# A change to a kernel

A Trainium2 kernel in Tile. Each change is traced through the code before it is run; then its result is given, and at the end why.

## The inputs

The reference program's inputs, by name, type and shape:

~~~text
x: float32 [32, 64, 256]
cond_1024: float32 [32, 256]
L0_cond_W: float32 [256, 512]
L0_cond_b: float32 [256]
L0_cond_alpha: float32 [256]
L0_ffn_W_A: float32 [8, 64, 256]
L0_ffn_W_B: float32 [8, 512, 64]
L0_ffn_W_up: float32 [8, 512, 256]
L0_ffn_W_down: float32 [8, 256, 512]
L1_cond_Wx: float32 [256, 256]
L1_cond_Wh: float32 [256, 256]
L1_cond_b: float32 [256]
L1_ffn_w1: float32 [1024, 256]
L1_ffn_w2: float32 [256, 1024]
~~~

## The kernel

This version passes the check below. Parts that the changes do not touch are left out, as marked.

~~~python
from contextlib import ExitStack
import concourse.bass as bass
import concourse.tile as tile
from concourse import mybir
from concourse._compat import with_exitstack
from concourse.masks import make_identity
F32 = mybir.dt.float32
BF = mybir.dt.bfloat16
I32 = mybir.dt.int32
U32 = mybir.dt.uint32
AF = mybir.ActivationFunctionType
ALU = mybir.AluOpType
AX = mybir.AxisListType
PSUM = bass.MemoryType.PSUM
DRAM = bass.MemoryType.DRAM
SP = mybir.EngineType.SP
P = 128
B, T, D = 32, 64, 256
KC = D // P
TB = 256
NB = B * T // TB
NS = TB // B
TT = TB // P
# ... lines 24 to 42 stand in the diff
HID = 1024
HC = HID // P
EPS = 1e-5
MAGIC = 1.5 * 2.0**23
@with_exitstack
def two_layer_kernel(
    ctx: ExitStack,
    tc: tile.TileContext,
    x_tok: bass.AP,
    x_t: bass.AP,
# ... lines 53 to 66 left out
):
    nc = tc.nc
    const = ctx.enter_context(tc.tile_pool(name="const", bufs=1))
    keep = ctx.enter_context(tc.tile_pool(name="keep", bufs=1))
    blk = ctx.enter_context(tc.tile_pool(name="blk", bufs=3))
    work = ctx.enter_context(tc.tile_pool(name="work", bufs=3))
    small = ctx.enter_context(tc.tile_pool(name="small", bufs=4))
    wts_p = ctx.enter_context(tc.tile_pool(name="wts_p", bufs=WB))
    dram = ctx.enter_context(tc.tile_pool(name="dram", bufs=1, space=DRAM))
    ps_s = ctx.enter_context(tc.tile_pool(name="ps_s", bufs=2, space=PSUM))
    ps_g = ctx.enter_context(tc.tile_pool(name="ps_g", bufs=1, space=PSUM))
    ps_u = ctx.enter_context(tc.tile_pool(name="ps_u", bufs=1, space=PSUM))
    ps_m = ctx.enter_context(tc.tile_pool(name="ps_m", bufs=3, space=PSUM))
    def load(ap, tag, eng=None):
        t = const.tile(list(ap.shape), F32, tag=tag, name=tag)
        (eng or nc.sync).dma_start(out=t, in_=ap)
        return t
    def load_bias(ap, tag):
# ... lines 85 to 113 stand in the diff
    nc.gpsimd.affine_select(
        out=before_f, in_=ones[:, 0:P], pattern=[[1, P]], compare_op=ALU.is_gt,
        fill=0.0, base=0, channel_multiplier=-1,
    )
    before = const.tile([P, P], BF, tag="before", name="before")
    nc.vector.tensor_copy(before, before_f)
    half = const.tile([P, TT, 2], F32, tag="half", name="half")
# ... lines 121 to 157 stand in the diff
        for i in range(3):
            rows = slice(32 * i, 32 * (i + 1))
            nc.vector.tensor_copy(part, t)
            nc.vector.tensor_copy(out3[rows, :], part[rows, :])
# ... lines 162 to 169 stand in the diff
    nc.gpsimd.memset(magic, MAGIC)
    leak1 = const.tile([P, KC], F32, tag="leak1", name="leak1")
# ... lines 172 to 184 stand in the diff
            nc.sync.dma_start(
                out=w_ab[par::2, h * R : (h + 1) * R, 0:WBC].rearrange("q r f -> r q f"),
                in_=w_b[par * R : (par + 1) * R, :, h * WBC : (h + 1) * WBC],
            )
    for kc in range(KC):
        for h in range(2):
            c0 = WBC + kc * P + h * R
            nc.sync.dma_start(
# ... lines 193 to 204 stand in the diff
                nc.tensor.matmul(
# ... lines 206 to 212 stand in the diff
            for kc in range(KC):
                for j in range(G):
                    f = c * P + j * GW
                    nc.tensor.matmul(
                        pst[j * GW : (j + 1) * GW, c, s], w[:, kc, f : f + GW], hp[:, kc, :],
                        start=False, stop=(kc == KC - 1), skip_group_check=True,
                    )
# ... lines 220 to 226 stand in the diff
        s = slice(t * B, (t + 1) * B)
        if t:
            hp = hs[k][:, :, (t - 1) * B : t * B]
        else:
            hp = hs[k - 1][:, :, TB - B : TB] if k else condT
        v = small.tile([P, KC, B], F32, tag="v", name="v")
        nc.vector.tensor_tensor(v, hp, leak, ALU.mult)
        recur(ps1[k], wc, hp, t)
        g = small.tile([P, KC, B], F32, tag="g", name="g")
        nc.scalar.activation(g, ps1[k][:, :, s], AF.Sigmoid)
        gz = small.tile([P, KC, B], F32, tag="gz", name="gz")
        nc.vector.tensor_tensor(gz, g, xT[k][:, :, s], ALU.mult)
        pre = small.tile([P, KC, B], F32, tag="pre", name="pre")
        nc.vector.tensor_tensor(pre, gz, v, ALU.add)
        nc.scalar.activation(hs[k][:, :, s], pre, AF.Tanh)
# ... lines 242 to 275 stand in the diff
            bestf.unsqueeze(2).to_broadcast([P, TT * 2, E]), ALU.is_equal,
        )
# ... lines 278 to 292 stand in the diff
            for u in range(tt):
                nc.tensor.matmul(pr[:, tt, :], ones_b, both[:, u, :], start=False, stop=False)
            nc.tensor.matmul(pr[:, tt, :], before, both[:, tt, :], start=False, stop=True)
        for tt in range(TT):
            nc.vector.tensor_tensor(taken, taken, both[:, tt, :], ALU.add)
        row = small.tile([P, TT, E], F32, tag="row", name="row")
        nc.vector.tensor_tensor(row, pr, ebase.unsqueeze(1).to_broadcast([P, TT, E]), ALU.add)
        mine = small.tile([P, TT * 2, E], F32, tag="mine", name="mine")
        mine4 = mine.rearrange("p (t i) e -> p t i e", t=TT)
        for i in range(2):
            nc.vector.tensor_tensor(mine4[:, :, i, :], sel4[:, :, i, :], row, ALU.mult)
        slot = small.tile([P, TT * 2], I32, tag="slot", name="slot")
        slot_f = small.tile([P, TT * 2], F32, tag="slot_f", name="slot_f")
# ... lines 306 to 316 stand in the diff
            out=xg_rows[:, :],
            out_offset=bass.IndirectOffsetOnAxis(ap=slot, axis=0),
            in_=rows, in_offset=None, bounds_check=E * REG - 1, oob_is_err=True,
        )
        for _, other in scatters + [(k, z) for z in spare]:
            tc.declare_no_dep(s.ins, other.ins, reason="rows of their own")
        for k0, other in fetches:
# ... lines 324 to 330 stand in the diff
            return
# ... lines 332 to 388 stand in the diff
    wab, wue, wde, xg, xgT, ghT, aT, ys = {}, {}, {}, {}, {}, {}, {}, {}
# ... lines 390 to 400 stand in the diff
        f = nc.sync.dma_start(out=xg[i], in_=xg_rows[bass.ds(r_i, P), :])
        for k0, other in scatters:
            if k0 > k:
                tc.declare_no_dep(f.ins, other.ins, reason="a tile that was full before")
        if k < NB - 1:
            for other in behind + spare:
                tc.declare_no_dep(f.ins, other.ins, reason="a tile that was full before")
        fetches.append((k, f))
        wab[i] = wts_p.tile([P, WBC + WAC], F32, tag="wab", name=f"wab{i}")
        nc.sync.dma_start(out=wab[i], in_=w_ab[bass.ds(e_i, 1)].rearrange("o p c -> (o p) c"))
        wue[i] = wts_p.tile([P, KC, F], F32, tag="wue", name=f"wue{i}")
# ... lines 412 to 414 left out
    def t_turn(i):
        pt = ps_m.tile([P, KC, P], F32, tag="m", name="ptx")
# ... lines 417 to 420 left out
    def t_gh(i):
        pt = ps_m.tile([P, P], F32, tag="m", name="pgh")
        for kc in range(KC):
# ... lines 424 to 459 left out
    def t_down(i):
        y = ps_m.tile([P, D], F32, tag="m", name="y")
        for f in range(FC):
            nc.tensor.matmul(
                y, aT[i][:, f, :], wde[i][:, f, :],
                start=(f == 0), stop=(f == FC - 1),
            )
            if f == 1:
                yield
        ys[i] = work.tile([P, D], F32, tag="ys", name=f"ys{i}")
        nc.scalar.activation(ys[i], y, AF.Identity, scale=xg[i][:, D + 1 : D + 2])
        s = nc.gpsimd.indirect_dma_start(
            out=yd_rows[:, :],
            out_offset=bass.IndirectOffsetOnAxis(ap=xg[i][:, D : D + 1].bitcast(I32), axis=0),
            in_=ys[i][:, :], in_offset=None, bounds_check=YROWS - 1, oob_is_err=True,
        )
        for other in stores:
            tc.declare_no_dep(s.ins, other.ins, reason="rows of their own, or read by nobody")
        stores.append(s)
    def tiles():
        loaded = 0
        for j in range(-2, NT + 1):
            while ready[0] < min(j + 3, NT):
                yield None
            while loaded < min(j + 1 + AHEAD, ready[0]):
                t_load(loaded)
                loaded += 1
            if 0 <= j < NT:
                t_g(j)
                yield 0.7
                for _ in t_up(j):
                    yield 0.9
                yield 0.9
# ... lines 493 to 498 stand in the diff
                for _ in t_down(j - 1):
                    yield 0.9
                yield 0.9
    acc, yk = {}, {}
    def fetch(k):
        acc[k] = wts_p.tile([P, TT, D], F32, tag="wab", name=f"acc{k}")
        nc.sync.dma_start(out=acc[k], in_=x_tok[:, k])
        yk[k] = wts_p.tile([P, 2, TT, D], F32, tag="wde", name=f"yk{k}")
        for i in range(2):
            r0 = i * B * T + k * TB
            nc.sync.dma_start(
                out=yk[k][:, i], in_=yd_rows[r0 : r0 + TB, :].rearrange("(t p) d -> p t d", p=P)
            )
    def combine(k):
        for i in range(2):
            nc.vector.tensor_tensor(acc[k], acc[k], yk[k][:, i], ALU.add)
    ps2 = {}
    xn, pre2 = {}, {}
    def x_turn(k):
        xn[k] = work.tile([P, KC, TB], F32, tag="xn", name="xn", bufs=2)
        pt = ps_m.tile([P, KC, TB], F32, tag="m", name="pt")
        for c in range(KC):
            for tt in range(TT):
                nc.tensor.transpose(
                    pt[:, c, tt * P : (tt + 1) * P], acc[k][:, tt, c * P : (c + 1) * P], ident
                )
        nc.scalar.activation(xn[k], pt, AF.Copy)
# ... lines 526 to 533 stand in the diff
        s = slice(t * B, (t + 1) * B)
        if t:
            hp = hs2[k][:, :, (t - 1) * B : t * B]
        else:
            hp = hs2[k - 1][:, :, TB - B : TB] if k else condT
        recur(ps2[k], wh, hp, t)
# ... lines 540 to 547 stand in the diff
        pm = ps_m.tile([P, 1], F32, tag="m", name="pm")
        nc.tensor.matmul(pm, ones[:, 0:P], part, start=True, stop=True)
        s = const.tile([P, 1], F32, tag=f"s_{name}", name=f"s_{name}")
        nc.vector.tensor_scalar(s, pm, 1.0 / (P * n1 * n2), EPS, ALU.mult, ALU.max)
        inv = small.tile([P, 1], F32, tag="inv", name="inv")
        nc.vector.reciprocal(inv, s)
        q = const.tile([P, n1, n2], BF, tag=f"q_{name}", name=f"q_{name}")
        wq[name] = q if name == "w1" else q.rearrange("p k (a d) -> p (k a) d", d=D)
        ws_[name] = s
        yield
        nc.vector.tensor_scalar(src, src, inv, 1.0, ALU.mult, ALU.min)
        yield
        nc.vector.tensor_scalar(src, src, -1.0, MAGIC, ALU.max, ALU.add)
        yield
        nc.vector.tensor_scalar(q, src, -MAGIC, None, ALU.add)
        yield
    def scales(am, s_w, tag):
        n = am.shape[1]
        nc.vector.tensor_scalar(am, am, EPS, None, ALU.max)
        sc = small.tile([P, n], F32, tag=f"qs{tag}", name="qs")
        nc.vector.reciprocal(sc, am)
        nc.vector.tensor_scalar(sc, sc, 127.0, None, ALU.mult)
        dq = small.tile([P, n], F32, tag=f"dq{tag}", name="dq")
        nc.vector.tensor_scalar(dq, am, 1.0 / 127.0, s_w, ALU.mult, ALU.mult)
        return sc, dq
    def integers(r, src, sc, tag):
        n = src.shape[-1]
        nc.scalar.activation(r, src, AF.Identity, bias=magic, scale=sc)
# ... lines 576 to 640 stand in the diff
                pass
    def pull(g, cost):
        while cost > 0:
            c = next(g, None)
            if c is None:
# ... lines 646 to 714 stand in the diff
    xs = i["x"].transpose(1, 0, 2).reshape(B * T, D)
    return {
        "x_tok": xs.reshape(NB, TT, P, D).transpose(2, 0, 1, 3),
        "x_t": xs.reshape(NB, TB, KC, P).transpose(3, 0, 2, 1),
        "cond_t": split(i["cond_1024"].T, KC),
        "w_c": split(i["L0_cond_W"].T, 2 * KC),
        "b_c": i["L0_cond_b"].reshape(1, D),
        "alpha": i["L0_cond_alpha"].reshape(KC, P).T,
        "w_a": split(i["L0_ffn_W_A"].reshape(E * R, D).T, KC),
# ... lines 724 to 732 left out
def kernel(**inputs):
# ... lines 734 to 739 left out
    for name, a in _layouts({k: _np.asarray(v) for k, v in inputs.items()}).items():
        a = _np.ascontiguousarray(a)
        arrays[f"in_{name}_dram"] = a
        args.append(nc.dram_tensor(f"in_{name}_dram", a.shape, F32, kind="ExternalInput").ap())
    args.append(nc.dram_tensor("out_dram", (B * T, D), F32, kind="ExternalOutput").ap())
# ... lines 745 to 749 left out
~~~

## The check

Each version is built for the chip and then run in the instruction-level simulator with its race detector on. The run must end, and the outputs must be finite and agree with the reference within bounds. A version can fail by a data race, a semaphore race, a deadlock, NaN or inf, wrong values, a read of memory that it has not written, or a refusal by the build. The simulator fills memory that was never written with NaN and refuses most reads of bytes that still belong to an earlier tile. Tile gives a tile its slot at its first write; tiles of one tag take their slots in the order in which the code first writes them, while other ready work may be reordered; a deadlock over slots is found when the kernel is built. The race detector takes semaphore waits and drains, with what follows from them, as order. Queue order serves between TensorE's matmuls and transposes, except in the row-tile case below; on another engine it does not order a compute instruction's write after an earlier compute instruction's read, whatever the distance. It also counts as data races, when nothing orders them, two engines on one PSUM bank and 32-partition quadrant, reads included; two matmuls from different row tiles of one tiling mode into one bank and quadrant; and two Pool instructions in which different Q7 cores both read or both write the same 16 partitions, the cores being counted from each operand's start partition. A wait on an engine's compute instruction covers its earlier compute instructions. Most reads of SBUF or PSUM bytes last written under another tensor's name are refused, padding included.

## Change 1, to the kernel above

~~~diff
--- before.py
+++ after.py
@@ -24,19 +24,20 @@
 E, R, F = 8, 64, 512
 FC = F // P
 NTT = NB * TT
-ZR = TB + P
-REG = B * T + P
+JT = B * T // P + 1
+REG = (JT + 1) * P
 NT = (2 * B * T - E) // P + E
 DONE = [max(0, 2 * TB // P * (k + 1) - E + 1) for k in range(NB - 1)] + [NT]
-NS_T = NT - 2 * B * T // P
-ROWS = E * REG + NS_T * P
+ROWS = E * REG
 RW = D + 2
-YROWS = 2 * B * T + (E + NS_T) * P
+YROWS = 2 * B * T + P
 G = 4
 GW = P // G
 WBC = F // 2
 WAC = KC * P
-STEP = 1.6
+STEP = 1.5
+LAG = 5
+WARM = 0.22
 AHEAD = 3
 WB = AHEAD + 2
 XB = AHEAD + 4
@@ -85,29 +86,28 @@
         t = const.tile([3 * 32, D], F32, tag=tag, name=tag)
         nc.vector.memset(t, 0.0)
         for i in range(3):
-            nc.gpsimd.dma_start(out=t[32 * i : 32 * i + 1, :], in_=ap)
+            nc.sync.dma_start(out=t[32 * i : 32 * i + 1, :], in_=ap)
         return t
     xT = {}
     def load_xT(k):
         xT[k] = blk.tile([P, KC, TB], F32, tag="xT", name=f"xT{k}")
         nc.sync.dma_start(out=xT[k], in_=x_t[:, k])
+    warm_in = const.tile([P, 512], BF, tag="warm_in", name="warm_in")
+    nc.vector.memset(warm_in, 0.0)
+    ones = const.tile([P, TB], F32, tag="ones", name="ones")
+    nc.vector.memset(ones, 1.0)
     wc = load(w_c, "wc")
     load_xT(0)
-    condT = load(cond_t, "condT", nc.gpsimd)
-    bc3 = load_bias(b_c, "bc")
-    al = load(alpha, "al", nc.gpsimd)
+    condT = load(cond_t, "condT", nc.scalar)
+    bc1 = load(b_c, "bc1", nc.scalar)
+    al = load(alpha, "al", nc.scalar)
     load_xT(1)
     wa = load(w_a, "wa")
-    wx = load(w_x, "wx")
-    wh = load(w_h, "wh")
-    bh3 = load_bias(b_h, "bh")
-    w1f = load(w1, "wf", nc.gpsimd)
+    bc3 = load_bias(b_c, "bc")
     ident = const.tile([P, P], F32, tag="ident", name="ident")
     make_identity(nc, ident)
     ident_b = const.tile([P, P], BF, tag="identb", name="ident_b")
     nc.vector.tensor_copy(ident_b, ident)
-    ones = const.tile([P, TB], F32, tag="ones", name="ones")
-    nc.gpsimd.memset(ones, 1.0)
     ones_b = const.tile([P, P], BF, tag="onesb", name="ones_b")
     nc.gpsimd.memset(ones_b, 1.0)
     before_f = const.tile([P, P], F32, tag="before_f", name="before_f")
@@ -121,37 +121,20 @@
     nc.gpsimd.memset(half, 0.5)
     eid = const.tile([P, E], F32, tag="eid", name="eid")
     ebase = const.tile([P, E], F32, tag="ebase", name="ebase")
-    tno = const.tile([1, NT], F32, tag="tno", name="tno")
-    tnoP = const.tile([1, NT], F32, tag="tnoP", name="tnoP")
-    given = keep.tile([1, E], F32, tag="given", name="given")
-    base = keep.tile([1, E + 1], F32, tag="base", name="base")
-    cum = keep.tile([1, E + 1], F32, tag="cum", name="cum")
+    jno = const.tile([P, JT, E], F32, tag="jno", name="jno")
+    pno = const.tile([P, 1], F32, tag="pno", name="pno")
+    left = keep.tile([P, JT, E], F32, tag="left", name="left")
     htok = keep.tile([P, NTT, 2, RW], F32, tag="htok", name="htok")
-    zrow = keep.tile([P, E, RW], F32, tag="zrow", name="zrow")
-    zsp = [wts_p.tile([P, RW], F32, tag="xg", name="zsp", bufs=XB) for _ in range(NS_T)]
-    def more_constants():
-        nc.gpsimd.iota(eid, [[1, E]], channel_multiplier=0, allow_small_or_imprecise_dtypes=True)
-        nc.gpsimd.iota(ebase, [[REG, E]], channel_multiplier=0, allow_small_or_imprecise_dtypes=True)
-        nc.gpsimd.iota(tno, [[1, NT]], channel_multiplier=0, allow_small_or_imprecise_dtypes=True)
-        nc.gpsimd.iota(tnoP, [[P, NT]], channel_multiplier=0, allow_small_or_imprecise_dtypes=True)
-        nc.gpsimd.memset(given, 0.0)
-        nc.gpsimd.iota(
-            base, [[REG, E + 1]], channel_multiplier=0, allow_small_or_imprecise_dtypes=True
-        )
-        nc.gpsimd.memset(cum, 0.0)
-        nc.gpsimd.iota(
-            htok[:, :, :, D].bitcast(I32), [[P, NTT], [B * T, 2]], channel_multiplier=1
-        )
-        nc.gpsimd.memset(zrow, 0.0)
-        nc.gpsimd.iota(
-            zrow[:, :, D].bitcast(I32), [[P, E]], base=2 * B * T, channel_multiplier=1
-        )
-        for i, z in enumerate(zsp):
-            nc.gpsimd.memset(z, 0.0)
-            nc.gpsimd.iota(
-                z[:, D : D + 1].bitcast(I32), [[0, 1]], base=2 * B * T + (E + i) * P,
-                channel_multiplier=1,
-            )
+    zrow = keep.tile([P, RW], F32, tag="zrow", name="zrow")
+    free = dict(allow_small_or_imprecise_dtypes=True)
+    nc.gpsimd.iota(eid, [[1, E]], channel_multiplier=0, **free)
+    nc.gpsimd.iota(ebase, [[REG, E]], channel_multiplier=0, **free)
+    nc.gpsimd.iota(htok[:, :, :, D].bitcast(I32), [[P, NTT], [B * T, 2]], channel_multiplier=1)
+    nc.gpsimd.iota(jno, [[1, JT], [0, E]], channel_multiplier=0, **free)
+    nc.gpsimd.iota(pno, [[0, 1]], channel_multiplier=1, **free)
+    nc.gpsimd.memset(left, 1.0)
+    nc.gpsimd.memset(zrow, 0.0)
+    nc.gpsimd.iota(zrow[:, D : D + 1].bitcast(I32), [[0, 1]], base=2 * B * T, channel_multiplier=1)
     def split3(t, tag):
         out3 = const.tile([3 * 32, D], BF, tag=f"{tag}3", name=f"{tag}3")
         part = small.tile([3 * 32, D], BF, tag="part3", name="part3", bufs=1)
@@ -162,8 +145,6 @@
             if i < 2:
                 nc.vector.tensor_tensor(t, t, part, ALU.subtract)
         return out3
-    bc3 = split3(bc3, "bc")
-    bh3 = split3(bh3, "bh")
     ones3 = const.tile([3 * 32, TB], BF, tag="ones3", name="ones3")
     nc.vector.memset(ones3, 1.0)
     magic = const.tile([P, 1], F32, tag="magic", name="magic")
@@ -172,13 +153,8 @@
     nc.vector.tensor_scalar(leak1, al, -1.0, 1.0, ALU.mult, ALU.add)
     leak = const.tile([P, KC, B], F32, tag="leak", name="leak")
     nc.vector.tensor_copy(leak, leak1.unsqueeze(2).to_broadcast([P, KC, B]))
-    more_constants()
     xg_rows = dram.tile([ROWS, RW], F32, tag="xg_rows", name="xg_rows")
     yd_rows = dram.tile([YROWS, D], F32, tag="yd_rows", name="yd_rows")
-    spare = [
-        nc.sync.dma_start(out=xg_rows[E * REG + i * P : E * REG + (i + 1) * P, :], in_=z)
-        for i, z in enumerate(zsp)
-    ]
     w_ab = dram.tile([E, P, WBC + WAC], F32, tag="w_ab", name="w_ab")
     for par in range(2):
         for h in range(2):
@@ -193,12 +169,23 @@
                 out=w_ab[:, :, c0 : c0 + R].rearrange("e p r -> p e r"),
                 in_=wa[:, kc, :].rearrange("p (e r) -> p e r", e=E),
             )
+    spare = [nc.sync.dma_start(out=xg_rows[JT * P : (JT + 1) * P, :], in_=zrow)]
+    wx = load(w_x, "wx")
+    wh = load(w_h, "wh")
+    bh3 = load_bias(b_h, "bh")
+    w1f = load(w1, "w1f")
+    w2f = load(w2.rearrange("p (k a) d -> p k (a d)", k=KC), "w2f")
+    def warm(us):
+        idle = ps_m.tile([P, 512], F32, tag="m", name="idle")
+        for _ in range(max(1, round(us / WARM))):
+            nc.tensor.matmul(idle, warm_in[:, 0:P], warm_in, start=True, stop=True)
     hs, hs2 = {}, {}
-    def prefill(pst, w, w0, bias3, src):
+    def prefill(pst, w, w0, bias, src):
+        lhs, rhs = bias
         for c in range(KC):
             cols = slice(c * P, (c + 1) * P)
             nc.tensor.matmul(
-                pst[:, c, :], bias3[:, cols], ones3,
+                pst[:, c, :], lhs[:, cols], rhs,
                 start=(c == 0), stop=False, skip_group_check=True,
             )
             for kc in range(KC):
@@ -206,7 +193,7 @@
                     pst[:, c, :], w[:, w0 + kc, cols], src[:, kc, :],
                     start=False, stop=(kc == KC - 1), skip_group_check=True,
                 )
-                yield 0.55
+                yield 0.4
     def recur(pst, w, hp, t):
         s = slice(t * B, (t + 1) * B)
         for c in range(KC):
@@ -220,7 +207,24 @@
     ps1 = {}
     def pre1(k):
         ps1[k] = ps_s.tile([P, KC, TB], F32, tag="s1", name=f"s1_{k}")
-        yield from prefill(ps1[k], wc, KC, bc3, xT[k])
+        yield from prefill(ps1[k], wc, KC, (bc3, ones3), xT[k])
+    def pre1_first():
+        ps1[0] = ps_s.tile([P, KC, TB], F32, tag="s1", name="s1_0")
+        for s in (slice(0, B), slice(B, TB)):
+            for c in range(KC):
+                cols = slice(c * P, (c + 1) * P)
+                nc.tensor.matmul(
+                    ps1[0][:, c, s], bc1[:, cols], ones[0:1, s],
+                    start=(c == 0 and s.start == 0), stop=False, skip_group_check=True,
+                )
+                for kc in range(KC):
+                    nc.tensor.matmul(
+                        ps1[0][:, c, s], wc[:, KC + kc, cols], xT[0][:, kc, s],
+                        start=False, stop=(kc == KC - 1), skip_group_check=True,
+                    )
+                    if s.start and kc:
+                        yield 0.8
+            yield 0.0
     def step1(k, t):
         if t == 0:
             hs[k] = blk.tile([P, KC, TB], F32, tag="hs", name=f"hs{k}")
@@ -242,34 +246,42 @@
     taken = keep.tile([P, E], BF, tag="taken", name="taken")
     nc.gpsimd.memset(taken, 0.0)
     scatters, fetches, zeros = [], [], []
-    def route(k):
-        sc = small.tile([P, TT, E], F32, tag="sc", name="sc")
-        for tt in range(TT):
-            cols = slice(tt * P, (tt + 1) * P)
-            pg = ps_m.tile([P, E * R], F32, tag="m", name="pg")
-            for kc in range(KC):
-                nc.tensor.matmul(
-                    pg, hs[k][:, kc, cols], wa[:, kc, :],
-                    start=(kc == 0), stop=(kc == KC - 1),
-                )
-                if kc == 0:
-                    yield 0.9
-            sq = work.tile([P, E, R], F32, tag="sq", name="sq", bufs=2)
-            nc.scalar.activation(sq, pg.rearrange("p (e r) -> p e r", e=E), AF.Square)
-            nc.vector.tensor_reduce(sc[:, tt, :], sq, AX.X, ALU.add)
-            yield 0.9
-        top = small.tile([P, TT, E], F32, tag="top", name="top")
-        best = small.tile([P, TT, E], U32, tag="best", name="best")
-        for tt in range(TT):
-            nc.vector.max(top[:, tt, :], sc[:, tt, :])
-            nc.vector.max_index(best[:, tt, :], top[:, tt, :], sc[:, tt, :])
+    sc, top, best = {}, {}, {}
+    def score(k, tt):
+        if tt == 0:
+            sc[k] = small.tile([P, TT, E], F32, tag="sc", name="sc")
+            top[k] = small.tile([P, TT, E], F32, tag="top", name="top")
+            best[k] = small.tile([P, TT, E], U32, tag="best", name="best")
+        cols = slice(tt * P, (tt + 1) * P)
+        pg = ps_m.tile([P, E * R], F32, tag="m", name="pg")
+        for kc in range(KC):
+            nc.tensor.matmul(
+                pg, hs[k][:, kc, cols], wa[:, kc, :],
+                start=(kc == 0), stop=(kc == KC - 1),
+            )
+            if kc == 0:
+                yield 0.86
+        sq = work.tile([P, E, R], F32, tag="sq", name="sq", bufs=2)
+        nc.scalar.activation(sq, pg.rearrange("p (e r) -> p e r", e=E), AF.Square)
+        nc.vector.tensor_reduce(sc[k][:, tt, :], sq, AX.X, ALU.add)
+        nc.vector.max(top[k][:, tt, :], sc[k][:, tt, :])
+        nc.vector.max_index(best[k][:, tt, :], top[k][:, tt, :], sc[k][:, tt, :])
+        yield 0.86
+        pt = ps_m.tile([P, D], F32, tag="m", name="pth")
+        for c in range(KC):
+            nc.tensor.transpose(pt[:, c * P : (c + 1) * P], hs[k][:, c, cols], ident)
+        nc.scalar.activation(
+            htok[:, k * TT + tt, :, 0:D], pt.unsqueeze(1).to_broadcast([P, 2, D]), AF.Copy
+        )
+        yield 0.35
+    def place(k):
         root = small.tile([P, TT, 2], F32, tag="root", name="root")
-        nc.gpsimd.tensor_tensor(root, top[:, :, 0:2], half, ALU.pow)
+        nc.gpsimd.tensor_tensor(root, top[k][:, :, 0:2], half, ALU.pow)
         dif = small.tile([P, TT, 2], F32, tag="dif", name="dif")
         for i in range(2):
             nc.gpsimd.tensor_tensor(dif[:, :, i], root[:, :, i], root[:, :, 1 - i], ALU.subtract)
         bestf = small.tile([P, TT * 2], F32, tag="bestf", name="bestf")
-        nc.vector.tensor_copy(bestf.rearrange("p (t i) -> p t i", t=TT), best[:, :, 0:2])
+        nc.vector.tensor_copy(bestf.rearrange("p (t i) -> p t i", t=TT), best[k][:, :, 0:2])
         sel = small.tile([P, TT * 2, E], F32, tag="sel", name="sel")
         nc.vector.tensor_tensor(
             sel, eid.unsqueeze(1).to_broadcast([P, TT * 2, E]),
@@ -278,15 +290,7 @@
         both = small.tile([P, TT, E], BF, tag="both", name="both")
         sel4 = sel.rearrange("p (t i) e -> p t i e", t=TT)
         nc.vector.tensor_tensor(both, sel4[:, :, 0, :], sel4[:, :, 1, :], ALU.add)
-        for tt in range(TT):
-            cols = slice(tt * P, (tt + 1) * P)
-            pt = ps_m.tile([P, D], F32, tag="m", name="pth")
-            for c in range(KC):
-                nc.tensor.transpose(pt[:, c * P : (c + 1) * P], hs[k][:, c, cols], ident)
-            nc.scalar.activation(
-                htok[:, k * TT + tt, :, 0:D], pt.unsqueeze(1).to_broadcast([P, 2, D]), AF.Copy
-            )
-            yield 0.8
+        yield 0.0
         pr = ps_m.tile([P, TT, E], F32, tag="m", name="prk")
         for tt in range(TT):
             nc.tensor.matmul(pr[:, tt, :], ones_b, taken, start=True, stop=False)
@@ -306,11 +310,12 @@
         nc.vector.tensor_reduce(slot_f, mine, AX.X, ALU.add)
         nc.vector.tensor_copy(slot, slot_f)
         nc.scalar.activation(htok[:, k * TT : (k + 1) * TT, :, D + 1], dif, AF.Sigmoid)
-        yield 0.8
         for tt in range(TT):
             for i in range(2):
                 j = tt * 2 + i
                 scatter(k, htok[:, k * TT + tt, i, :], slot[:, j : j + 1])
+        yield 0.3
+        make_table(k)
         yield 0.1
     def scatter(k, rows, slot):
         s = nc.gpsimd.indirect_dma_start(
@@ -324,7 +329,8 @@
             if k0 < k:
                 tc.declare_no_dep(s.ins, other.ins, reason="tiles that were full before")
         scatters.append((k, s))
-    tables, first, ready = {}, [], [0]
+    tables, first, ready, since, now = {}, [], [0], [], [0]
+    behind = []
     def make_table(k):
         m = DONE[k] - ready[0]
         if not m:
@@ -332,57 +338,48 @@
         pc = ps_m.tile([P, E], F32, tag="m", name="pc")
         nc.tensor.matmul(pc, ones_b, taken, start=True, stop=True)
         last = k == NB - 1
-        te = small.tile([1, E], F32, tag="te", name="te")
+        if last:
+            write_zeros(pc)
+        te = small.tile([P, E], F32, tag="te", name="te")
         up = 0.5 - 0.5 / P
-        nc.vector.tensor_scalar(te, pc[0:1, :], 1.0 / P, up if last else -up, ALU.mult, ALU.add)
+        nc.vector.tensor_scalar(te, pc, 1.0 / P, up if last else -up, ALU.mult, ALU.add)
         nc.vector.tensor_scalar(te, te, MAGIC, -MAGIC, ALU.add, ALU.add)
-        nc.vector.tensor_tensor(te, te, given, ALU.subtract)
-        nc.vector.tensor_tensor_scan(cum[:, 1:], ones[0:1, 0:E], te, 0.0, ALU.mult, ALU.add)
-        step = small.tile([1, E], F32, tag="step", name="step")
-        nc.vector.tensor_tensor(step, base[:, 1:], base[:, 0:E], ALU.subtract)
-        nc.vector.scalar_tensor_tensor(step, te, -float(P), step, ALU.mult, ALU.add)
-        past = small.tile([1, m, E], F32, tag="past", name="past")
-        nc.vector.tensor_tensor(
-            past, cum[:, 1:].unsqueeze(1).to_broadcast([1, m, E]),
-            tno[:, 0:m].unsqueeze(2).to_broadcast([1, m, E]), ALU.is_le,
+        av = small.tile([P, JT, E], F32, tag="av", name="av", bufs=2)
+        nc.vector.tensor_tensor(av, jno, te.unsqueeze(1).to_broadcast([P, JT, E]), ALU.is_lt)
+        nc.vector.tensor_tensor(av, av, left, ALU.mult)
+        nth = small.tile([P, JT * E], F32, tag="nth", name="nth", bufs=2)
+        avf = av.rearrange("p j e -> p (j e)")
+        nc.vector.tensor_tensor_scan(nth, ones[:, 0 : JT * E], avf, 0.0, ALU.mult, ALU.add)
+        past = small.tile([P, JT * E], F32, tag="past", name="past", bufs=2)
+        nc.vector.tensor_scalar(past, nth, pno, None, ALU.is_le)
+        at = small.tile([P, 1], F32, tag="at", name="at")
+        nc.vector.tensor_reduce(at, past, AX.X, ALU.add)
+        j = small.tile([P, 1], F32, tag="j", name="j")
+        nc.vector.tensor_scalar(j, at, 1.0 / E, -0.5 + 0.5 / E, ALU.mult, ALU.add)
+        nc.vector.tensor_scalar(j, j, MAGIC, -MAGIC, ALU.add, ALU.add)
+        tab = small.tile([P, 2], F32, tag="tab", name="tab")
+        nc.vector.scalar_tensor_tensor(tab[:, 0:1], j, -float(E), at, ALU.mult, ALU.add)
+        nc.vector.tensor_scalar(j, j, float(P), None, ALU.mult)
+        nc.vector.scalar_tensor_tensor(
+            tab[:, 1:2], tab[:, 0:1], float(REG), j, ALU.mult, ALU.add
         )
-        tab = small.tile([1, 2, m], F32, tag="tab", name="tab")
-        nc.vector.tensor_reduce(tab[:, 0, :], past, AX.X, ALU.add)
-        nc.vector.tensor_tensor(past, past, step.unsqueeze(1).to_broadcast([1, m, E]), ALU.mult)
-        nc.vector.tensor_reduce(tab[:, 1, :], past, AX.X, ALU.add)
-        nc.vector.scalar_tensor_tensor(
-            tab[:, 1, :], tnoP[:, 0:m], base[:, 0:1], tab[:, 1, :], ALU.add, ALU.add
-        )
-        nc.vector.tensor_scalar(tab[:, 0, :], tab[:, 0, :], float(E - 1), None, ALU.min)
-        tables[k] = keep.tile([1, 2, m], I32, tag=f"table{k}", name=f"table{k}")
+        tables[k] = keep.tile([P, 2], I32, tag=f"table{k}", name=f"table{k}")
         nc.vector.tensor_copy(tables[k], tab)
-        if k == NB - 2:
-            zslot = small.tile([1, E], I32, tag="zslot", name="zslot", bufs=1)
-            nc.vector.tensor_tensor(zslot, pc[0:1, :], ebase[0:1, :], ALU.add)
-            zeros.extend(range(E))
-            zeros.append(zslot)
         if not last:
-            nc.vector.tensor_scalar(cum, cum, float(m), None, ALU.min)
-            used = small.tile([1, E], F32, tag="used", name="used")
-            nc.vector.tensor_tensor(used, cum[:, 1:], cum[:, 0:E], ALU.subtract)
-            nc.vector.tensor_tensor(given, given, used, ALU.add)
-            nc.vector.scalar_tensor_tensor(
-                base[:, 0:E], used, float(P), base[:, 0:E], ALU.mult, ALU.add
-            )
+            nc.vector.scalar_tensor_tensor(avf, nth, float(m), avf, ALU.is_le, ALU.mult)
+            nc.vector.tensor_tensor(left, left, av, ALU.subtract)
         first.extend((k, j) for j in range(m))
+        since.extend([now[0]] * m)
         ready[0] = DONE[k]
-    behind = []
-    def write_zeros(n):
-        for _ in range(min(n, len(zeros) - 1)):
-            e = zeros.pop(0)
+    def write_zeros(counts):
+        zslot = small.tile([1, E], I32, tag="zslot", name="zslot", bufs=1)
+        nc.vector.tensor_tensor(zslot, counts[0:1, :], ebase[0:1, :], ALU.add)
+        for e in range(E):
             r_e = nc.values_load(
-                zeros[-1][0:1, e : e + 1], [SP], min_val=e * REG, max_val=e * REG + B * T - TB,
-                skip_runtime_bounds_check_because="a count of at most the tokens before",
-            )
-            z = nc.sync.dma_start(
-                out=xg_rows[bass.ds(r_e, ZR), :].rearrange("(q p) d -> p q d", p=P),
-                in_=zrow[:, e, :].unsqueeze(1).to_broadcast([P, ZR // P, RW]),
-            )
+                zslot[0:1, e : e + 1], [SP], min_val=e * REG, max_val=e * REG + B * T,
+                skip_runtime_bounds_check_because="a count of at most all tokens",
+            )
+            z = nc.sync.dma_start(out=xg_rows[bass.ds(r_e, P), :], in_=zrow)
             for other in [x for _, x in scatters + fetches] + behind + spare:
                 tc.declare_no_dep(z.ins, other.ins, reason="rows nobody had so far")
             behind.append(z)
@@ -390,11 +387,11 @@
     def t_load(i):
         k, j = first[i]
         e_i = nc.values_load(
-            tables[k][0:1, 0, j : j + 1], [SP], min_val=0, max_val=E - 1,
-            skip_runtime_bounds_check_because="held to E - 1 when the table is made",
+            tables[k][j : j + 1, 0:1], [SP], min_val=0, max_val=E - 1,
+            skip_runtime_bounds_check_because="a remainder of a division by E",
         )
         r_i = nc.values_load(
-            tables[k][0:1, 1, j : j + 1], [SP], min_val=0, max_val=ROWS - P,
+            tables[k][j : j + 1, 1:2], [SP], min_val=0, max_val=ROWS - P,
             skip_runtime_bounds_check_because="tiles start in a region or in the spare one",
         )
         xg[i] = wts_p.tile([P, RW], F32, tag="xg", name=f"xg{i}", bufs=XB)
@@ -493,6 +490,8 @@
             if 0 <= j + 1 < NT:
                 t_gh(j + 1)
             if j + 2 < NT:
+                while now[0] < since[j + 2] + LAG:
+                    yield None
                 t_turn(j + 2)
             yield 0.9
             if 0 <= j - 1:
@@ -526,8 +525,38 @@
     def x_mm(k, i):
         if i == 0:
             ps2[k] = ps_s.tile([P, KC, TB], F32, tag="s1", name=f"s2_{k}")
-            pre2[k] = prefill(ps2[k], wx, 0, bh3, xn[k])
+            pre2[k] = prefill(ps2[k], wx, 0, (bh3, ones3), xn[k])
         next(pre2[k], None)
+    def x_first():
+        xn[0] = work.tile([P, KC, TB], F32, tag="xn", name="xn", bufs=2)
+        ps2[0] = ps_s.tile([P, KC, TB], F32, tag="s1", name="s2_0")
+        def turn(tt):
+            s = slice(tt * P, (tt + 1) * P)
+            pt = ps_m.tile([P, KC, P], F32, tag="m", name="pt")
+            for c in range(KC):
+                nc.tensor.transpose(pt[:, c, :], acc[0][:, tt, c * P : (c + 1) * P], ident)
+            nc.scalar.activation(xn[0][:, :, s], pt, AF.Copy)
+        def mm(s):
+            for c in range(KC):
+                cols = slice(c * P, (c + 1) * P)
+                nc.tensor.matmul(
+                    ps2[0][:, c, s], bh3[:, cols], ones3[:, s],
+                    start=(c == 0 and s.start == 0), stop=False, skip_group_check=True,
+                )
+                for kc in range(KC):
+                    nc.tensor.matmul(
+                        ps2[0][:, c, s], wx[:, kc, cols], xn[0][:, kc, s],
+                        start=False, stop=(kc == KC - 1), skip_group_check=True,
+                    )
+        turn(0)
+        warm(0.44)
+        mm(slice(0, B))
+        yield
+        mm(slice(B, P))
+        yield
+        turn(1)
+        yield
+        mm(slice(P, TB))
     def step2(k, t):
         if t == 0:
             hs2[k] = blk.tile([P, KC, TB], F32, tag="hs", name=f"hs2_{k}")
@@ -540,8 +569,6 @@
         nc.scalar.activation(hs2[k][:, :, s], ps2[k][:, :, s], AF.Tanh)
     wq, ws_ = {}, {}
     def quant_w(name, src):
-        if src is None:
-            src = load(w2.rearrange("p (k a) d -> p k (a d)", k=KC), "wf", nc.gpsimd)
         n1, n2 = src.shape[1], src.shape[2]
         part = small.tile([P, 1], F32, tag="part", name="part")
         nc.vector.tensor_reduce(part, src, AX.XY, ALU.add, apply_absolute_value=True)
@@ -576,65 +603,65 @@
         q = work.tile([P, n], BF, tag=f"q{tag}", name="q", bufs=2)
         nc.vector.tensor_scalar(q, r, -MAGIC, 127.0, ALU.add, ALU.min)
         return q
-    h1, dq1, q1, q1T, q2, dq2, am2, q2T = {}, {}, {}, {}, {}, {}, {}, {}
-    def a_in(k):
-        ph = ps_m.tile([P, TT, D], F32, tag="m", name="ph")
-        for tt in range(TT):
-            for c in range(KC):
-                nc.tensor.transpose(
-                    ph[:, tt, c * P : (c + 1) * P], hs2[k][:, c, tt * P : (tt + 1) * P], ident
+    h1, dq1, q1, q1T, q2, dq2, q2T = {}, {}, {}, {}, {}, {}, {}
+    def half_of(u):
+        return u // TT, u % TT
+    def a_in(u):
+        k, tt = half_of(u)
+        ph = ps_m.tile([P, D], F32, tag="m", name="ph")
+        for c in range(KC):
+            nc.tensor.transpose(
+                ph[:, c * P : (c + 1) * P], hs2[k][:, c, tt * P : (tt + 1) * P], ident
+            )
+        am = small.tile([P, 1], F32, tag="ama", name="am")
+        nc.vector.tensor_reduce(am, ph, AX.X, ALU.max, apply_absolute_value=True)
+        sc, dq1[u] = scales(am, ws_["w1"], "a")
+        r = work.tile([P, D], F32, tag="ra", name="r", bufs=2)
+        q1[u] = integers(r, ph, sc, "a")
+    def a_turn(u):
+        pt = ps_m.tile([P, KC, P], BF, tag="m", name="ptb")
+        for c in range(KC):
+            nc.tensor.transpose(pt[:, c, :], q1[u][:, c * P : (c + 1) * P], ident_b)
+        q1T[u] = work.tile([P, KC, P], BF, tag="qTa", name="qT", bufs=2)
+        nc.vector.tensor_scalar(q1T[u], pt, -128.0, None, ALU.max)
+    am2 = {}
+    def a_mm(u):
+        h1[u] = wts_p.tile([P, HID], F32, tag="wue", name="h1")
+        am2[u] = small.tile([P, HID // 512], F32, tag="amb", name="am")
+        pm = ps_g.tile([P, HID // 512, 512], F32, tag="g", name="pm1")
+        for o in range(HID // 512):
+            cols = slice(o * 512, (o + 1) * 512)
+            for kc in range(KC):
+                nc.tensor.matmul(
+                    pm[:, o, :], q1T[u][:, kc, :], wq["w1"][:, kc, cols],
+                    start=(kc == 0), stop=(kc == KC - 1),
                 )
-        am = small.tile([P, TT], F32, tag="ama", name="am")
-        nc.vector.tensor_reduce(am, ph, AX.X, ALU.max, apply_absolute_value=True)
-        sc, dq1[k] = scales(am, ws_["w1"], "a")
-        r = work.tile([P, TT, D], F32, tag="ra", name="r", bufs=1)
-        q1[k] = [integers(r[:, tt], ph[:, tt], sc[:, tt : tt + 1], "a") for tt in range(TT)]
-    def a_turn(k):
-        pt = ps_m.tile([P, TT, KC, P], BF, tag="m", name="ptb")
-        for tt in range(TT):
-            for c in range(KC):
-                nc.tensor.transpose(pt[:, tt, c, :], q1[k][tt][:, c * P : (c + 1) * P], ident_b)
-        q1T[k] = work.tile([P, TT, KC, P], BF, tag="qTa", name="qT", bufs=2)
-        nc.vector.tensor_scalar(q1T[k], pt, -128.0, None, ALU.max)
-    def a_mm(k, tt, o):
-        if o == 0:
-            h1[k, tt] = wts_p.tile([P, HID], F32, tag="wue", name="h1")
-            pm1[0] = ps_g.tile([P, HID // 512, 512], F32, tag="g", name="pm1")
-        cols = slice(o * 512, (o + 1) * 512)
-        for kc in range(KC):
-            nc.tensor.matmul(
-                pm1[0][:, o, :], q1T[k][:, tt, kc, :], wq["w1"][:, kc, cols],
-                start=(kc == 0), stop=(kc == KC - 1),
-            )
-        nc.scalar.activation(
-            h1[k, tt][:, cols], pm1[0][:, o, :], AF.Gelu, scale=dq1[k][:, tt : tt + 1]
-        )
-    pm1 = [None]
-    def b_max(k, tt):
-        am2[k, tt] = small.tile([P, 1], F32, tag="amb", name="am")
-        nc.vector.tensor_reduce(
-            am2[k, tt], h1[k, tt], AX.X, ALU.max, apply_absolute_value=True
-        )
-    def b_int(k, tt):
-        sc, dq2[k, tt] = scales(am2[k, tt], ws_["w2"], "b")
-        q2[k, tt] = integers(h1[k, tt], h1[k, tt], sc, "b")
-    def b_turn(k, tt):
+            nc.scalar.activation(h1[u][:, cols], pm[:, o, :], AF.Gelu, scale=dq1[u])
+            nc.vector.tensor_reduce(
+                am2[u][:, o : o + 1], h1[u][:, cols], AX.X, ALU.max, apply_absolute_value=True
+            )
+    def b_int(u):
+        am = small.tile([P, 1], F32, tag="amc", name="am")
+        nc.vector.tensor_tensor(am, am2[u][:, 0:1], am2[u][:, 1:2], ALU.max)
+        sc, dq2[u] = scales(am, ws_["w2"], "b")
+        q2[u] = integers(h1[u], h1[u], sc, "b")
+    def b_turn(u):
         pt = ps_m.tile([P, HC, P], BF, tag="m", name="ptb")
         for c in range(HC):
-            nc.tensor.transpose(pt[:, c, :], q2[k, tt][:, c * P : (c + 1) * P], ident_b)
-        q2T[k, tt] = work.tile([P, HC, P], BF, tag="qTb", name="qT", bufs=2)
-        nc.vector.tensor_scalar(q2T[k, tt], pt, -128.0, None, ALU.max)
-    def b_mm(k, tt):
+            nc.tensor.transpose(pt[:, c, :], q2[u][:, c * P : (c + 1) * P], ident_b)
+        q2T[u] = work.tile([P, HC, P], BF, tag="qTb", name="qT", bufs=2)
+        nc.vector.tensor_scalar(q2T[u], pt, -128.0, None, ALU.max)
+    def b_mm(u):
+        k, tt = half_of(u)
         po = ps_u.tile([P, D], F32, tag="u", name="po")
         for c in range(HC):
             nc.tensor.matmul(
-                po, q2T[k, tt][:, c, :], wq["w2"][:, c, :],
+                po, q2T[u][:, c, :], wq["w2"][:, c, :],
                 start=(c == 0), stop=(c == HC - 1),
             )
         o = work.tile([P, D], F32, tag="o", name="o")
-        nc.vector.scalar_tensor_tensor(o, po, dq2[k, tt], acc[k][:, tt, :], ALU.mult, ALU.add)
-        r0 = k * TB + tt * P
-        nc.sync.dma_start(out=out[r0 : r0 + P, :], in_=o)
+        nc.vector.scalar_tensor_tensor(o, po, dq2[u], acc[k][:, tt, :], ALU.mult, ALU.add)
+        nc.sync.dma_start(out=out[u * P : (u + 1) * P, :], in_=o)
     def run(*gens):
         for g in gens:
             for _ in g:
@@ -646,69 +673,111 @@
                 break
             cost -= c
         return cost
-    tile_s = tiles()
-    run(pre1(0))
-    for k in range(NB + 1):
-        if k + 2 < NB:
-            load_xT(k + 2)
-        routing = route(k - 1) if k else None
-        ahead = pre1(k + 1) if k + 1 < NB else iter(())
-        t = 0
-        while t < NS if k < NB else routing:
-            left = STEP
-            if k < NB:
-                step1(k, t)
-            if routing:
-                left = pull(routing, 0.8)
-                if left > 0:
-                    make_table(k - 1)
-                    routing = None
-                left += STEP - 0.8
-            write_zeros(2)
-            if t % 2:
-                left -= 0.5 - pull(ahead, 0.5)
-            pull(tile_s, left)
-            t += 1
-        if routing:
-            run(routing)
-            make_table(k - 1)
-        if k == NB - 1:
-            write_zeros(E)
-    def slowly(*gens):
-        for g in gens:
-            for _ in g:
-                for _ in range(8):
-                    yield
-    quants = slowly(quant_w("w1", w1f), quant_w("w2", None))
-    for _ in tile_s:
-        next(quants, None)
-    run(quants)
-    BESIDE = [
-        [(b_int, -2, 1), (a_in, -1)],
-        [(b_turn, -2, 0), (x_turn, 1)],
-        [(a_turn, -1), (b_mm, -2, 0)],
-        [(a_mm, -1, 0, 0), (b_turn, -2, 1), (x_mm, 1, 0)],
-        [(a_mm, -1, 0, 1), (x_mm, 1, 1)],
-        [(a_mm, -1, 1, 0), (b_mm, -2, 1), (b_max, -1, 0)],
-        [(a_mm, -1, 1, 1), (x_mm, 1, 2), (b_int, -1, 0)],
-        [(x_mm, 1, 3), (b_max, -1, 1), (combine, 2)],
-    ]
-    fetch(0)
-    fetch(1)
-    combine(0)
-    x_turn(0)
-    for i in range(2 * KC):
-        x_mm(0, i)
-    combine(1)
-    for k in range(NB + 2):
-        if k + 2 < NB:
-            fetch(k + 2)
-        for t in range(NS):
-            if k < NB:
+    def issue():
+        nonlocal bc3, bh3
+        tile_s = tiles()
+        pre_a = pre1_first()
+        warm(3.3)
+        next(pre_a)
+        for k in range(NB + 1):
+            if k + 2 < NB:
+                load_xT(k + 2)
+            ahead = pre1(k + 1) if k + 1 < NB else iter(())
+            placing = place(k - 1) if k else iter(())
+            for t in range(NS if k < NB else 5):
+                if k < NB:
+                    step1(k, t)
+                now[0] += 1
+                if t == 0:
+                    routing = score(k - 1, 1) if k else iter(())
+                if t == 2:
+                    run(routing)
+                    next(placing, None)
+                if t == 4 and k < NB:
+                    routing = score(k, 0)
+                left = pull(pre_a, STEP)
+                if t in (3, 4):
+                    next(placing, None)
+                    left -= 0.2
+                if k == 0 and t == 0:
+                    bc3 = split3(bc3, "bc")
+                if k == 0 and t == 6:
+                    bh3 = split3(bh3, "bh")
+                if k or t:
+                    left -= 0.4 - pull(ahead, 0.4)
+                left = pull(routing, left)
+                left = pull(tile_s, left)
+                if left > 0.2 and ready[0] < 9:
+                    warm(left - 0.2)
+            run(placing)
+            run(ahead)
+        def slowly(*gens):
+            for g in gens:
+                for _ in g:
+                    for _ in range(8):
+                        yield
+        quants = slowly(quant_w("w1", w1f), quant_w("w2", w2f))
+        now[0] += LAG
+        for _ in tile_s:
+            now[0] += 1
+            next(quants, None)
+        run(quants)
+        U = [[], []]
+        U[0] = [
+            [(b_mm, -3), (a_in, -1)],
+            [(x_mm, 1, 0), (b_int, -2)],
+            [(a_turn, -1), (x_mm, 1, 1)],
+            [(a_mm, -1), (b_turn, -2)],
+        ]
+        U[1] = [
+            [(b_mm, -3), (a_in, -1)],
+            [(x_mm, 1, 2), (combine, 2), (b_int, -2)],
+            [(a_turn, -1), (x_mm, 1, 3)],
+            [(a_mm, -1), (b_turn, -2), (x_turn, 2)],
+        ]
+        fetch(0)
+        fetch(1)
+        warm(9.0)
+        combine(0)
+        first_x = x_first()
+        next(first_x)
+        combine(1)
+        for k in range(NB):
+            if k + 2 < NB:
+                fetch(k + 2)
+            for t in range(NS):
                 step2(k, t)
-            for what, off, *rest in BESIDE[t]:
-                if 0 <= k + off < NB:
-                    what(k + off, *rest)
+                if k == 0 and t < 3:
+                    next(first_x, None)
+                if k == 0 and t == 3:
+                    x_turn(1)
+                if k == 0 and t > 3:
+                    x_mm(1, t - 4)
+                u = k * TT + t // 4
+                for what, off, *rest in U[u % 2][t % 4]:
+                    if what in (x_mm, combine, x_turn):
+                        if k + off < NB and (k or what is not x_mm):
+                            what(k + off, *rest)
+                    elif u + off >= 0:
+                        what(u + off)
+        u = NB * TT
+        a_in(u - 1)
+        b_mm(u - 3)
+        b_int(u - 2)
+        warm(1.3)
+        a_turn(u - 1)
+        warm(0.44)
+        a_mm(u - 1)
+        b_turn(u - 2)
+        warm(0.66)
+        b_mm(u - 2)
+        b_int(u - 1)
+        warm(2.64)
+        b_turn(u - 1)
+        warm(0.66)
+        b_mm(u - 1)
+    with tc.manual_schedule(engines={mybir.EngineType.PE}):
+        issue()
 def _layouts(i):
     def split(a, n):
         return a.reshape(n, P, *a.shape[1:]).swapaxes(0, 1)
~~~

### Trace

1. Hunks in order.
- Constants: `JT` = 17, `REG` = 2304, `NT` = 39, `ROWS` = 18432, `YROWS` = 4224.
- Loads: queues changed; new `warm_in`, `bc1`; `ones` memset on VectorE.
- Constants on Pool: `jno`, `pno`, `left`, `zrow` as [P, RW]; `zsp` gone.
- `split3` calls moved into `issue`.
- `spare` is one DMA into `xg_rows`; `w1f`, `w2f` get separate tags; `warm` writes tag "m".
- `prefill` takes a pair; `pre1_first` fills `ps1[0]` in two column pieces.
- `route` becomes `score` and `place`; `place` calls `make_table`.
- `make_table` spans 128 partitions; `write_zeros(pc)` runs at the last block.
- `t_load` reads `tables[k][j : j + 1, ...]`; `tiles` gains a `LAG` gate.
- `x_first` fills `ps2[0]` piecewise.
- MLP stages indexed by half block u.
- `issue` runs under `tc.manual_schedule` for PE.

2. SBUF space. Added per partition: `w2f` 2·1024·4 = 8192 B, `bc1` 1024, `warm_in` 1024, `jno` and `left` 544 each, `av`, `nth`, `past` 2·544 each = 3264, `amc` about 128. Freed: `zrow` 8256 → 1032, "ra" 2048·1 → 1024·2 unchanged, "qTa" 2048 → 1024 in total. Net about +6 KiB. The total cannot be formed, because the expert tiles stand in omitted lines. PSUM tags are unchanged: 2 + 2 + `ps_u` + 3, and `idle` is one bank.

3. Accumulation bits in `pre1_first`. `ps1[0]` is [P, 2, 256] fp32, one bank. The Trainium skill, PSUM — Partial Sum Buffer, states that a start clears the bits of the bank, and later matmuls overwrite where the bit is clear. Only `start=(c == 0 and s.start == 0)` starts. Bias matmuls for columns 32..255 therefore overwrite, and the `wc` matmuls add. The first `next(pre_a)` stops at `yield 0.0` after the first slice, before `step1(0, 0)`. After it, `pull(pre_a, 1.5)` takes 0.8 twice and so issues both c of the second slice before `step1(0, 1)`. `x_first` follows the same pattern: columns 0..31 before step 0, 32..127 after t=0, the turn after t=1, 128..255 after t=2, needed at t=4.

4. Row tiles. The `bc1` matmul has K=1 at partition 0 and accumulates into the bank that K=128 matmuls write. Are these different row tiles of one tiling mode? Both start at row 0 and the modes differ, so the counted case of two row tiles in one mode does not arise.

5. `bc3` rebinding. `pre1(1)` is a generator whose body runs at its first pull. `if k or t` delays that to t=1, after `bc3 = split3(bc3, "bc")` at t=0. `bh3` is split at t=6, long before `x_first`.

6. Order of scoring. `score(k, 0)` is made at t=4, after `step1(k, 3)` wrote columns 96..127. Its cost is 0.86 + 0.86 + 0.35, with a budget of 0.9 at t=4 and about 1.1 at t=5..7, so it finishes by t=6. `score(k-1, 1)` is finished by `run(routing)` at t=2, before the first `next(placing)`. At t=3 come ranks and scatters, at t=4 `make_table`. For k=8 the range of 5 reaches t=4. Slots of "hs" and "sc" are released in code order.

7. Table arithmetic. `DONE` = 0, 1, 5, 9, 13, 17, 21, 39. `at` for partition p counts flat positions with `nth` ≤ p, which is the index j·8+e of the (p+1)-th available tile. The rounding at/8 − 0.4375 gives the floor. With too few tiles, `at` = 136, so j = 17, e = 0 and the row is 2176 = `JT * P`, the `spare` rows. Full tiles after block k number at least (512(k+1) − 8·127)/128; for k=1 that is above 0, hence at least 1 = `DONE[1]`. So only the last table reaches the spare tile. The total of ceilings is at most (4096 + 8·127)/128 → 39 = `NT`. `left` loses exactly the first m tiles. The f32 to I32 copy holds exact integers, at most 7·2304 + 16·128.

8. Zero rows. `write_zeros` writes 128 rows from count + e·REG; with count ≤ 2048 they end at or below 2176, clear of the spare rows and inside the region. A partial tile reads token rows and then zero rows, all written. Fetches of the last table keep their dependence on `behind` and `spare` (`if k < NB - 1` only), and on all scatters, since none has `k0 > k`. `zslot` reads `pc` on VectorE, the engine that computes `te`.

9. Stores of padding rows. Previously each region and each spare tile had its own target: `zrow` iota `[[P, E]]` and `base=2 * B * T + (E + i) * P`. Now `zrow[:, D]` holds 4096 + p for every expert, and `YROWS` has only 128 such rows. Are indices unique inside one scatter? Padding rows are consecutive p, so they are. Across scatters? Take expert 0 with 500 tokens and expert 1 with 520. Their last tiles hold 12 and 120 zero rows, starting at p = 0, so both scatters write `yd_rows` rows 4096..4107. Every spare tile also writes all 128 rows.

10. What orders those two stores? `t_down` has `tc.declare_no_dep(s.ins, other.ins, ...)` against every earlier store, so Tile places no wait. The Trainium skill, DMA: Bandwidth & Descriptors, states that two DMAs on one queue are not ordered and only the completion semaphore orders them. Indirect order: "ys" has 3 slots, so the activation writing `ys[i]` waits for store i−3, and store i follows it. Stores i−1 and i−2 remain unordered by that path. The `xg` slots are reused only at distance `XB` = 7 and do not join neighbours. Whether Tile's semaphore reuse on the Pool queue makes neighbours wait is not printed and is not counted on.

11. Do padded tiles come as neighbours? The last table lists 18 tiles ordered by j, then e. Up to 8 are partial, and the spare ones come last. Counts near 512 per expert put the partial tiles at j = 3 and 4, at the end of the list, followed by the spare ones. With about 36 real tiles, three spare tiles 36, 37, 38 each write rows 4096..4223 in turn. Neighbouring stores therefore write the same DRAM bytes with nothing between them. Nobody reads those rows (`fetch` stops at 4095), so values are unaffected, but the writes overlap. The reason string already says "or read by nobody", yet the earlier version gave each such tile distinct rows.

12. Partition reads in `t_load`. `values_load` now reads partition j up to 17 on SP. The Trainium skill does not say whether this is restricted; all 128 partitions of `tables[k]` are written by the copy.

13. Second phase slots. "wab" has 5 slots: `acc[k]` is last read by `b_mm(2k+1)` in block k+2, while `acc[k+4]` is fetched at that block's start, five live. `x_turn(k+2)` at t=7 takes the "xn" slot of `xn[k]`, whose matmuls ended in block k−1. "qa", "qb", "qTa", "qTb" are each consumed within four steps with 2 slots. The tail covers `a_in(15)`, `b_mm` 13, 14, 15. For k=0 the table gives `x_turn(2)` at t=7 after `x_mm(1, 3)`; it reuses the slot of `xn[0]`, finished at t=2. `combine(2)` at t=5 precedes it. No cycle on PE order appears.

14. Weighing. Arithmetic, accumulation bits and slots close. Space and the partition-offset `values_load` stay open as build questions without evidence in the printed lines. The fault shown is the write-after-write overlap on `yd_rows` rows 4096..4223 between neighbouring indirect stores whose dependence is declared away. The forecast is a data race; a pass would need an unprinted wait between neighbouring stores.

Verdict before the run: it fails with a data race (chance of passing: 42 in 100).

### Result

The version failed with a data race.

~~~text
RaceCondition: Single-core race (core 0)
WRITE(yd_rows_149) without proper synchronization with prior op WRITE(yd_rows_149) that updates DMASW2_49 to 128, but this WRITE only waited on DMASW2_49 >= 112. Both are SDMA packets (numbered per (queue, engine) ring, over the whole run, in the order their producers registered them): prior is packet #58 on SWDGE queue 0 (qPoolDynamic) engine 15; current is packet #59 on SWDGE queue 0 (qPoolDynamic) engine 8: different SDMA engines of one queue, and nothing but a waited semaphore orders packets across engines. Remedy: wait the earlier DMA's semaphore before issuing the later one, or keep ever [cut]
Prior Instruction I-4351 :  PL DMACopy wait:S[Activation_49]>=223 out=[dt.float32@yd_rows_149_set:[[256, 4224], [1, 256]]] in=[dt.float32@ys26_4347_set:[[256, 128], [1, 256]], dt.int32@xg26_4088_set+256:[[258, 128], [1, 1]], R[Pool_val_4223_4349]] queue=qPoolDynamic mode=Copy oob_is_err=True cce_op=AluOpType.bypass single_packet=False ant_dge_precooked=False  update:S[DMASW2_49]+=16
Current Instruction I-4405 :  PL DMACopy wait:S[Activation_49]>=225 out=[dt.float32@yd_rows_149_set:[[256, 4224], [1, 256]]] in=[dt.float32@ys27_4401_set:[[256, 128], [1, 256]], dt.int32@xg27_4142_set+256:[[258, 128], [1, 1]], R[Pool_val_4223_4403]] queue=qPoolDynamic mode=Copy oob_is_err=True cce_op=AluOpType.bypass single_packet=False ant_dge_precooked=False  update:S[DMASW3_49]+=16
~~~

## Trying a fix

Steps 9 and 10 found it: I-4351 stores `ys26`, I-4405 stores `ys27`, both into `yd_rows`, and nothing awaits `DMASW2_49` at 128. Only tiles from `DONE[NB - 2]` = 21 on hold padding. Keeping order among those stores retains the single `zrow`. The message's remedy is cut.

~~~diff
--- before.py
+++ after.py
@@ -471,6 +471,6 @@
             in_=ys[i][:, :], in_offset=None, bounds_check=YROWS - 1, oob_is_err=True,
         )
-        for other in stores:
-            tc.declare_no_dep(s.ins, other.ins, reason="rows of their own, or read by nobody")
+        for other in stores[: DONE[NB - 2]]:
+            tc.declare_no_dep(s.ins, other.ins, reason="a full tile has rows of its own")
         stores.append(s)
     def tiles():
~~~

Stores 0 to 20 come from full tiles, whose target rows are unique. From store 22 on, each keeps its dependence on the stores of tiles 21 onwards, so overlapping padding rows are written one after another. No space is added, and a wait on an earlier store closes no cycle. The main risk is a fault in the second phase that the race hid, such as an unwritten read or a value. Chance of passing: 77 in 100.

The patched version passed the check.

The run confirms the patch, though not on a chip. It cures the fault: every padding row comes from tile 21 or later, and those stores now wait for each other. That gives up their overlap, for the full tiles of the last table too. In the cause, "nothing awaits" says too much: the message shows only that I-4405 does not wait for 128. Its remedy is not wholly cut either: the first choice, to wait for the earlier DMA's semaphore before issuing the later one, is printed. Separate target rows would also serve, but the spare tiles share one block of `xg_rows`.

## Why change 1 failed

Indirect stores that hit the same rows need a waited completion semaphore or an explicit GpSimd drain between them; for packets on different SDMA engines the message names the waited semaphore. The declared-away edge stood in the first kernel too, harmless there because each expert and each spare tile had 128 target rows of its own. In the failing version `fetch` reads only rows up to 4095, so only the checker objects.

The trace in hindsight. Steps 9 and 10 decided it, with the right cause. Step 6 is false in "a budget of 0.9 at t=4 and about 1.1 at t=5..7": `ahead` yields four times, so the budget is 1.3 at t=4 (0.9 only for k=0) and 1.5 afterwards; the conclusion holds. Step 11 rested on guessed counts and named spare tiles 36, 37, 38; the message names stores 26 and 27, the sixth and seventh of the last table's 18. The result settles step 10's doubt: no wait joins those neighbours. It also settles steps 2 and 12, both left open: the build accepted the space and the partition-offset `values_load`. Step 2 is false in "Net about +6 KiB": it leaves out of what is freed the old `past` (four slots of 18·8·4 = 576 B), most of the old `tab` and smaller tiles, so the net is nearer +3 KiB. No second fault was named, and the patched version showed none.

To carry over. When a change merges per-tile dummy rows of an indirect scatter into one shared range, check whether the stores have their dependence declared away; if so, stores that share rows are unordered unless another wait joins them, and the check counts that as a race even though nobody reads the rows.
